# A change to a kernel

A Trainium2 kernel in raw Bass. Each change is traced through the code before it is run; then its result is given, and at the end why.

## The inputs

From the reference program:

~~~python
kernel_name = 'mk_prb_d1_jaxref_r4_a898a2'
~~~

The reference program's inputs, by name, type and shape:

~~~text
L0_attn_x: float32 [2, 1024, 1024]
L0_attn_wq: float32 [1024, 1024]
L0_attn_wk: float32 [1024, 1024]
L0_attn_wv: float32 [1024, 1024]
L0_attn_wo: float32 [1024, 1024]
L0_ffn_W_q: int32 [524288]
L0_ffn_scale: float32 [16384]
L0_ffn_zero: float32 [16384]
~~~

## The kernel

This version passes the check below. Parts that the changes do not touch are left out, as marked.

~~~python
from contextlib import ExitStack
import concourse.bass as bass
from concourse import mybir
F32 = mybir.dt.float32
F16 = mybir.dt.float16
I32 = mybir.dt.int32
ALU = mybir.AluOpType
ACT = mybir.ActivationFunctionType
AX = mybir.AxisListType
RMAX = bass.bass_isa.ReduceOp.max
P = 128
B, S, D = 2, 1024, 1024
H, HD = 32, 32
TOK = B * S
IC = D // P
TT = TOK // P
QT = S // P
PAIRS = B * H
GROUP = 64
NG = D // GROUP
# ... lines 21 to 35 left out
CW = CHUNK * UNIT * P
# ... lines 37 to 50 left out
def wait(eng, sem, value):
    if isinstance(value, int) and value <= 0:
        return
    eng.wait_ge(sem, value)
def held(eng, value):
    return value if isinstance(value, int) else eng.snap(value)
def build(nc, x, wq, wk, wv, wo, w_packed, w_scale, w_zero, cos_t, sin_t, out):
# ... lines 58 to 62 left out
    x_tiles = x.rearrange("b (t p) d -> (b t) p d", p=P)
    out_tiles = out.rearrange("b (t p) d -> (b t) p d", p=P)
    with ExitStack() as whole:
        def sb(ctx, name, shape, dt):
            return ctx.enter_context(nc.sbuf_tensor(name, shape, dt))
        def sem(name):
            return whole.enter_context(nc.semaphore(name))
        banks = [whole.enter_context(nc.psum_tensor(f"bank{i}", [P, 512], F32)) for i in range(8)]
# ... lines 71 to 73 left out
        w_up = sb(whole, "w_up", [P, 5], F32)
# ... lines 75 to 78 left out
        xnT_h = sb(whole, "xnT_h", [P, IC, TOK], F16)
        xnT_l = sb(whole, "xnT_l", [P, IC, TOK], F16)
        def pow2_scales(dve, chain, c0, c1):
            cs = slice(c0, c1)
# ... lines 83 to 89 left out
        with step1:
            GT = 4
            w_raw = sb(step1, "w_raw", [P, IC, D], F32)
            wv_h = sb(step1, "wv_h", [P, IC, D], F16)
            wv_l = sb(step1, "wv_l", [P, IC, D], F16)
            xt = sb(step1, "xt", [P, 2, GT, D], F32)
            xh = sb(step1, "xh", [P, 2, D], F16)
            xl = sb(step1, "xl", [P, 2, D], F16)
            stats = sb(step1, "stats", [P, GT, 2, 6], F32)
            mv = sb(step1, "mv", [P, GT, 2], F32)
            sd = sb(step1, "sd", [P, GT], F32)
            ve = sb(step1, "ve", [P, GT], F32)
            rstd = sb(step1, "rstd", [P, GT], F32)
            tmp = sb(step1, "tmp", [P, GT], F32)
            shift = sb(step1, "shift", [P, GT], F32)
            v_st = sb(step1, "v_st", [P, 2, H, GT * VW], F16)
            wmx = sb(step1, "wmx", [P, 16], F32)
            s_id = sem("ident_ready")
            s_wv = [sem(f"wv_loaded{c}") for c in range(4)]
            s_bg = [sem(f"weight_loaded{c}") for c in range(4)]
            s_x = [sem(f"x_loaded{k}") for k in range(2)]
            s_chain = sem("dve_small_done")
            s_wmax = sem("wv_max_ready")
            s_wall = sem("wv_max_all_ready")
            s_wup = sem("wv_scale_ready")
            s_wh = sem("wv_high_ready")
            s_wl = sem("wv_low_ready")
            s_var = sem("variance_ready")
            s_sd = sem("deviation_ready")
            s_rs = sem("rstd_ready")
            s_xn = sem("xn_ready")
            s_xh = sem("xn_high_ready")
            s_xl = sem("xn_low_ready")
            s_tr = sem("xn_transposed")
            s_th = sem("xnT_high_stored")
            s_tl = sem("xnT_low_stored")
            s_v = sem("v_product_ready")
            s_vh = sem("v_high_ready")
            s_vl = sem("v_low_ready")
            s_vw = [sem(f"v_written{k}") for k in range(2)]
            s_bgm = sem("weight_slab_reduced")
            s_all4 = sem("weight_max_all_ready")
            NT1 = TT // GT
            slabs = [(w, c) for w in (wq, wk, wo) for c in range(4)]
            slab_view = [w.rearrange("(c p) n -> p c n", p=P)[:, 2 * c:2 * c + 2, :] for w, c in slabs]
            with nc.Block("norm_v") as block:
# ... lines 136 to 145 stand in the diff
                        if n >= 4:
# ... lines 147 to 155 stand in the diff
                    pool.wait_ge(s_id, 1)
                    pool.affine_select(out=ident[:], in_=ident[:], compare_op=ALU.not_equal, fill=1.0, base=0,
                                       pattern=[[-1, P]], channel_multiplier=1).then_inc(s_id, 1)
                    for k in range(2):
                        for h in range(GT):
                            pool.memset(v_st[:, k, :, (h + 1) * VW - 1:(h + 1) * VW], 1.0).then_inc(s_id, 1)
                    pool.wait_ge(s_wmax, 1)
                    pool.partition_all_reduce(w_absmax[:, 2:3], wmx[:, 4:5], P, RMAX).then_inc(s_wall, 1)
                    for it in range(NT1):
                        wait(pool, s_vh, 8 * (it + 1))
                        wait(pool, s_vl, 8 * (it + 1))
                        if it == 0:
                            pool.wait_ge(s_id, 2 + 2 * GT)
                        pool.dma_start(v_scr[it // 2, :, it % 2].rearrange("h p c -> p h c"), v_st[:, it % 2]).then_inc(s_vw[it % 2], 16)
                    pool.wait_ge(s_bgm, 13)
                    pool.partition_all_reduce(wmx[:, 13:16], wmx[:, 13:16], P, RMAX).then_inc(s_all4, 1)
                    for k in range(2):
# ... lines 173 to 181 stand in the diff
                            k, r = (t // GT) % 2, t % GT
                            if t >= 2 * GT and n == 0 and r == 0:
                                wait(act, s_vw[k], 16)
# ... lines 185 to 205 stand in the diff
                    done = [0]
                    def chain(ins):
# ... lines 208 to 218 stand in the diff
                        chain(nc.vector.tensor_copy(tmp[:, 0:1], w_up[:, 2:3]))
                        nc.vector.tensor_copy(tmp[:, 1:2], w_up[:, 2:3]).then_inc(s_wup, 1)
                        for c in range(IC):
                            dve.wait_ge(s_wh, c + 1)
                            nc.vector.scalar_tensor_tensor(wv_l[:, c, :], w_raw[:, c, :], w_up[:, 2:3], wv_h[:, c, :],
                                                           ALU.mult, ALU.subtract).then_inc(s_wl, 1)
                    def v_low(t):
                        for n in range(2):
                            dve.wait_ge(s_vh, 2 * t + n + 1)
                            k, r = (t // GT) % 2, t % GT
                            nc.vector.scalar_tensor_tensor(
                                v_st[:, k, 16 * n:16 * n + 16, r * VW + HD:r * VW + 2 * HD],
                                banks[4 + 2 * (t % 2) + n][:].rearrange("p (h d) -> p h d", d=HD), V_SCALE,
                                v_st[:, k, 16 * n:16 * n + 16, r * VW:r * VW + HD],
                                ALU.mult, ALU.subtract).then_inc(s_vl, 1)
                    slab = [0]
                    def slab_max():
                        n = slab[0]
                        if n < 12:
                            slab[0] += 1
# ... lines 239 to 245 stand in the diff
                                ins = nc.vector.bn_stats(stats[:, r, k, :], xt[:, it % 2, r, 512 * k:512 * k + 512])
                        chain(ins)
# ... lines 248 to 255 stand in the diff
                        chain(nc.vector.reciprocal(rstd[:], sd[:]))
                        chain(nc.vector.tensor_tensor(tmp[:], ve[:], rstd[:], ALU.mult))
                        chain(nc.vector.tensor_tensor(tmp[:], tmp[:], rstd[:], ALU.mult))
                        chain(nc.vector.tensor_scalar(tmp[:], tmp[:], -0.5, 1.5, ALU.mult, ALU.add))
                        chain(nc.vector.tensor_scalar(tmp[:], tmp[:], XN_SCALE, None, ALU.mult))
                        chain(nc.vector.tensor_tensor(rstd[:], rstd[:], tmp[:], ALU.mult))
# ... lines 262 to 282 stand in the diff
                        ins = nc.vector.tensor_reduce(wmx[:, 13 + w:14 + w], wmx[:, 4 * w:4 * w + 4], AX.X, ALU.max)
                    ins.then_inc(s_bgm, 1)
                    dve.wait_ge(s_all4, 1)
                    for src, dst in ((13, 0), (14, 1), (15, 3)):
                        chain(nc.vector.tensor_copy(w_absmax[:, dst:dst + 1], wmx[:, src:src + 1]))
                    pow2_scales(dve, chain, 0, 2)
                    pow2_scales(dve, chain, 3, 4)
                    chain(nc.vector.tensor_tensor(exp_scale[:], w_down[:, 0:1], w_down[:, 1:2], ALU.mult))
                    chain(nc.vector.tensor_scalar(exp_scale[:], exp_scale[:], 1.0 / (QK_SCALE * XN_SCALE) ** 2,
                                                  float(HD) ** -0.5, ALU.mult, ALU.mult))
                    chain(nc.vector.tensor_tensor(attn_scale[:], w_down[:, 2:3], w_down[:, 3:4], ALU.mult))
                    chain(nc.vector.tensor_scalar(attn_scale[:], attn_scale[:], 1.0 / (V_SCALE * XN_SCALE), None, ALU.mult))
                @block.tensor
# ... lines 296 to 304 stand in the diff
                            wait(pe, s_vl, 2 * (t - 2) + n + 1)
# ... lines 306 to 311 stand in the diff
                                ins = pe.matmul(acc[:], lo, wv_h[:, c, cols], start=False, stop=(c == IC - 1))
                            ins.then_inc(s_v, 1)
                    for t in range(TT):
                        for part, ready, read, bank in ((xh, s_xh, s_th, 0), (xl, s_xl, s_tl, 1)):
                            pe.wait_ge(ready, t + 1)
                            wait(pe, read, t - 1)
                            dst = banks[bank + 2 * (t % 2)][:].bitcast(F16)
                            for c in range(IC):
                                ins = pe.transpose(dst[:, c * P:(c + 1) * P], part[:, t % 2, c * P:(c + 1) * P], ident[:])
                            ins.then_inc(s_tr, 1)
                        if t >= 1:
                            v_product(t - 1)
                    v_product(TT - 1)
        step2 = ExitStack()
        with step2:
            HG = 8
            NGRP = H // HG
            raw = sb(step2, "qk_raw", [P, 2, IC, 256], F32)
            wh = sb(step2, "qk_wh", [P, 2, IC, 2, P], F16)
            wl = sb(step2, "qk_wl", [P, 2, IC, 2, P], F16)
            cosb = sb(step2, "cosb", [P, S], F32)
            sinb = sb(step2, "sinb", [P, S], F32)
            prod = sb(step2, "prod", [P, 2, 4, 512], F32)
# ... lines 335 to 338 left out
            s_raw = [sem(f"qk_weight_loaded{k}") for k in range(2)]
            s_qwh = sem("qk_weight_high")
            s_qwl = sem("qk_weight_low")
            s_ps = sem("qk_product_ready")
# ... lines 343 to 347 left out
            TC = TOK // 512
            CH = 2 * TC
            with nc.Block("qk") as block:
                @block.sync
                def _(sp):
# ... lines 353 to 355 left out
                    def load(g):
                        for w in range(2):
                            if not isinstance(g, int) or g > 0:
                                wait(sp, s_qwl, 2 * (g - 1) + w + 1)
                            sp.dma_start(raw[:, w], views[w][:, :, bass.ds(g * 256, 256)]).then_inc(s_raw[w], 16)
                    load(0)
                    with sp.Fori(1, NGRP) as g:
                        load(g)
                def chunk_out(eng, g, w, tc, part, ab, src):
                    scr = q_scr if w == 0 else k_scr
                    dst = scr[tc // 2, :, part, 16 * ab:16 * ab + 16, 512 * (tc % 2):512 * (tc % 2) + 512]
                    return eng.dma_start(dst[bass.ds(g * HG, HG)].rearrange("h i s -> h i s"), src)
                @block.gpsimd
                def _(pool):
                    def group(g):
                        for w in range(2):
                            for tc in range(TC):
                                m = w * TC + tc
                                k = m % 2
                                n = g * CH + m
                                wait(pool, s_pr, n + 1)
                                if m >= 2 or not isinstance(g, int):
                                    wait(pool, s_rl, 2 * (n - 1))
                                nc.gpsimd.tensor_tensor(rot[:, k, 0], prod[:, k, 0], prod[:, k, 1], ALU.subtract).then_inc(s_rot, 1)
                                nc.gpsimd.tensor_tensor(rot[:, k, 1], prod[:, k, 2], prod[:, k, 3], ALU.add).then_inc(s_rot, 1)
                    group(0)
                    with pool.Fori(1, NGRP) as g:
# ... lines 383 to 398 stand in the diff
                                n = g * CH + m
                                for ab in range(2):
                                    wait(act, s_rot, 2 * n + ab + 1)
                                    if ab == 0 and (m >= 2 or not first):
                                        wait(act, s_st[k], 64 * (g * (CH // 2) + m // 2))
                                    act.activation(rh[:, k, ab], rot[:, k, ab], ACT.Copy).then_inc(s_rh, 1)
                                wait(act, s_rl, 2 * (n + 1))
                                wait(act, s_rh, 2 * (n + 1))
# ... lines 407 to 432 stand in the diff
                            wait(dve, s_ps, n + 1)
                            if m >= 2 or not first:
                                wait(dve, s_rot, 2 * (n - 1))
                            s0 = 512 * (m % 2)
                            c, s = cosb[:, s0:s0 + 512], sinb[:, s0:s0 + 512]
                            even, odd = banks[2 * k][:], banks[2 * k + 1][:]
                            nc.vector.tensor_tensor(prod[:, k, 0], even, c, ALU.mult)
                            nc.vector.tensor_tensor(prod[:, k, 1], odd, s, ALU.mult)
                            nc.vector.tensor_tensor(prod[:, k, 2], even, s, ALU.mult)
                            nc.vector.tensor_tensor(prod[:, k, 3], odd, c, ALU.mult).then_inc(s_pr, 1)
                        def low(m):
                            k = m % 2
                            n = g * CH + m
                            for ab in range(2):
                                wait(dve, s_rh, 2 * n + ab + 1)
# ... lines 448 to 460 stand in the diff
                        first = isinstance(g, int)
                        for w in range(2):
                            wait(pe, s_qwh, 4 * g + 2 * w + 2)
                            wait(pe, s_qwl, 2 * g + w + 1)
                            for tc in range(TC):
                                m = w * TC + tc
                                k = m % 2
                                n = g * CH + m
                                if m >= 2 or not first:
                                    wait(pe, s_pr, n - 1)
                                for ab in range(2):
                                    acc = banks[2 * k + ab]
                                    for c in range(IC):
                                        hi = xnT_h[:, c, 512 * tc:512 * tc + 512]
                                        lo = xnT_l[:, c, 512 * tc:512 * tc + 512]
                                        pe.matmul(acc[:], wh[:, w, c, ab], hi, start=(c == 0), stop=False)
                                        pe.matmul(acc[:], wh[:, w, c, ab], lo, start=False, stop=False)
                                        ins = pe.matmul(acc[:], wl[:, w, c, ab], hi, start=False, stop=(c == IC - 1))
                                ins.then_inc(s_ps, 1)
                    group(0)
                    with pe.Fori(1, NGRP) as g:
                        group(g)
        step3_to_5(nc, whole, sb, sem, banks, ident, xnT_h, xnT_l, w_absmax, w_up, w_down, pow2_scales,
                   exp_scale, attn_scale, ffn_scale, q_scr, k_scr, v_scr, y_scr, o_scr, x_tiles, out_tiles,
                   wo, w_packed, w_scale, w_zero)
def step3_to_5(nc, whole, sb, sem, banks, ident, xnT_h, xnT_l, w_absmax, w_up, w_down, pow2_scales,
               exp_scale, attn_scale, ffn_scale, q_scr, k_scr, v_scr, y_scr, o_scr, x_tiles, out_tiles,
               wo, w_packed, w_scale, w_zero):
    wfT_h = sb(whole, "wfT_h", [P, IC, D], F16)
    wfT_l = sb(whole, "wfT_l", [P, IC, D], F16)
    step3 = ExitStack()
    with step3:
# ... lines 493 to 513 left out
        with nc.Block("unpack") as block:
# ... lines 515 to 527 left out
            def _(act):
                act.wait_ge(s_fu, 1)
                for t in range(OT):
                    wait(act, s_ft, 2 * (t - 1))
                    act.activation(wf_h[:, t % 2], wf[:, t], ACT.Copy, scale=w_up[:, 4:5]).then_inc(s_fh, 1)
                    act.wait_ge(s_ft, 2 * t + 1)
                    act.activation(wfT_h[:, :, t * P:(t + 1) * P],
                                   banks[2 * (t % 2)][:].bitcast(F16).rearrange("p (c s) -> p c s", s=P),
                                   ACT.Copy).then_inc(s_fth, 1)
            @block.vector
            def _(dve):
                done = [0]
                def chain(ins):
                    done[0] += 1
                    ins.then_inc(s_fc, 1)
                    dve.wait_ge(s_fc, done[0])
                dve.wait_ge(s_zs, 32)
                for t in range(OT):
# ... lines 546 to 551 left out
                    scale = zs[:, 1, t, :].unsqueeze(2).to_broadcast([P, NG, GROUP])
                    pairs = wf[:, t].rearrange("p (g m a) -> p a g m", g=NG, a=2)
                    for a in range(2):
                        ins = nc.vector.tensor_tensor(pairs[:, a], nib[:, k, a].rearrange("p (g m) -> p g m", g=NG), zero,
# ... lines 556 to 560 left out
                nc.vector.tensor_reduce(fmx[:, OT:OT + 1], fmx[:, 0:OT], AX.X, ALU.max).then_inc(s_fm, 1)
                dve.wait_ge(s_fa, 1)
                pow2_scales(dve, chain, 4, 5)
                nc.vector.tensor_scalar(ffn_scale[:], w_down[:, 4:5], 1.0 / XN_SCALE, None, ALU.mult).then_inc(s_fu, 1)
                for t in range(OT):
                    dve.wait_ge(s_fh, t + 1)
                    wait(dve, s_ft, 2 * (t - 1))
                    nc.vector.scalar_tensor_tensor(wf_l[:, t % 2], wf[:, t], w_up[:, 4:5], wf_h[:, t % 2],
                                                   ALU.mult, ALU.subtract).then_inc(s_fl, 1)
# ... lines 570 to 574 left out
            def _(pe):
                for t in range(OT):
                    for part, ready, read, bank in ((wf_h, s_fh, s_fth, 0), (wf_l, s_fl, s_ftl, 1)):
# ... lines 578 to 580 left out
                        for c in range(IC):
                            ins = pe.transpose(dst[:, c * P:(c + 1) * P], part[:, t % 2, c * P:(c + 1) * P], ident[:])
                        ins.then_inc(s_ft, 1)
    step4 = ExitStack()
    with step4:
        KR = 3 * HD
# ... lines 587 to 607 left out
        POOL_W = 10 * P
# ... lines 609 to 647 left out
        with nc.Block("attention") as block:
            @block.sync
            def _(sp):
# ... lines 651 to 674 left out
                def ffn_half(i, hf):
                    cs = slice(512 * hf, 512 * hf + 512)
                    last = i if hf == 0 else held(sp, i - 1)
# ... lines 678 to 680 left out
                    if store:
                        wait(sp, s_fe, 2 * last + hf + 1)
                    for what in (("load", "store") if hf == 0 else ("store", "load")):
                        if what == "store" and store:
                            sp.dma_start(y_scr[bass.ds(last, 1), :, cs].rearrange("a p c -> (a p) c"),
                                         y_st[:, cs]).then_inc(s_yw[hf], 16)
# ... lines 687 to 693 left out
                sp.dma_start(xf[:, 0:512], x_tiles[0, :, 0:512]).then_inc(s_xf[0], 16)
# ... lines 695 to 722 left out
            def _(pool):
# ... lines 724 to 736 left out
                def group_low(i):
                    wait(pool, s_oh, i)
                    nc.gpsimd.tensor_tensor(o_l[:], o32[:].rearrange("p t h d -> p (t h d)"), o_h[:],
                                            ALU.subtract).then_inc(s_ol, 1)
                def body(i, first, last):
                    for j in range(4):
                        n = 4 * i + j
                        for c in range(CHUNKS):
                            if c == 2 and j == 1 and not first:
                                group_low(i)
                            cs = slice((c + 1) * CW - POOL_W, (c + 1) * CW)
# ... lines 748 to 751 left out
                            nc.gpsimd.tensor_tensor(p_l[:, j % 2, cs], p32[:, cs], p_h[:, j % 2, cs],
                                                    ALU.subtract).then_inc(s_lop, 1)
# ... lines 754 to 756 left out
            def _(act):
                def copy_rows(i, j):
# ... lines 759 to 762 left out
                    act.activation(mT[:, j % 2, :], turn_bank[0:2 * QT].bitcast(F16)[:, 0:P], ACT.Copy).then_inc(s_mcp, 1)
                def copy_pv(i, j, half):
# ... lines 765 to 768 left out
                    act.activation(c32[:, 4 * half:4 * half + 4, :].rearrange("p t c -> p (t c)"),
                                   turn_bank[:, 0:4 * VW], ACT.Copy).then_inc(s_c, 1)
                def group_high(i):
                    wait(act, s_norm, 4 * i)
                    act.activation(o_h[:], o32[:].rearrange("p t h d -> p (t h d)"), ACT.Copy).then_inc(s_oh, 1)
                def group_out(i, part):
# ... lines 775 to 777 left out
                    act.activation(oT_s[:, part], turn_bank[:].bitcast(F16), ACT.Copy).then_inc((s_oth, s_otl)[part], 1)
                copy_rows(0, 0)
                def body(i, first, last):
                    for j in range(4):
                        n = 4 * i + j
                        def exps(u):
# ... lines 784 to 792 left out
                            act.activation(p32[:, 512 * u:512 * u + 512], b_bank[u % 3][:], ACT.Exp,
                                           scale=exp_scale[:]).then_inc(s_exp, 1)
                        def high(c):
# ... lines 796 to 798 left out
                            act.activation(p_h[:, j % 2, c * CW:(c + 1) * CW], p32[:, c * CW:(c + 1) * CW],
                                           ACT.Copy).then_inc(s_hi, 1)
# ... lines 801 to 829 left out
            def _(dve):
                dve.wait_ge(s_const, 7)
                def seg_max(i, j, s):
# ... lines 833 to 836 left out
                    nc.vector.tensor_reduce(mx[:, k0 // 512, t:t + 1], src, AX.X, ALU.max).then_inc(s_max, 1)
# ... lines 838 to 841 left out
                def max_high(i, j):
# ... lines 843 to 845 left out
                    nc.vector.tensor_scalar(m_row[:, 0:QT], row_max[:], -MAX_SCALE, None, ALU.mult).then_inc(s_mc, 1)
                def max_low(i, j):
                    n = 4 * i + j
                    wait(dve, s_mc, 2 * n + 2)
                    nc.vector.scalar_tensor_tensor(m_row[:, QT:2 * QT], row_max[:], -MAX_SCALE, m_row[:, 0:QT],
                                                   ALU.mult, ALU.subtract).then_inc(s_mr, 1)
# ... lines 852 to 855 left out
                def low(i, j, c):
                    n = 4 * i + j
                    cs = slice(c * CW, (c + 1) * CW - POOL_W)
# ... lines 859 to 862 left out
                    nc.vector.tensor_tensor(p_l[:, j % 2, cs], p32[:, cs], p_h[:, j % 2, cs], ALU.subtract).then_inc(s_lo, 1)
                def sum_parts(i, j):
                    wait(dve, s_c, 2 * (4 * i + j) + 2)
                    nc.vector.reciprocal(rsum[:], c32[:, :, 2 * HD])
                    nc.vector.tensor_tensor(osum[:], c32[:, :, 0:HD], c32[:, :, HD:2 * HD], ALU.add).then_inc(s_nc, 1)
                def normalise(i, j):
# ... lines 869 to 871 left out
                    nc.vector.tensor_tensor(o32[:, :, j % 4, :], osum[:], rsum[:].unsqueeze(2).to_broadcast([P, QT, HD]),
                                            ALU.mult).then_inc(s_norm, 1)
                def ffn_add(i, hf):
                    cs = slice(512 * hf, 512 * hf + 512)
# ... lines 876 to 878 left out
                    nc.vector.scalar_tensor_tensor(y_st[:, cs], ffn_bank[:], ffn_scale[:], xf[:, cs],
                                                   ALU.mult, ALU.add).then_inc(s_fe, 1)
# ... lines 881 to 926 left out
            def _(pe):
                pe.wait_ge(s_const, 7)
                def segment(i, j, s):
# ... lines 930 to 934 left out
                    ins = pe.matmul(a_bank[s % 3][:, 0:w], q_st[0:KR, k, t * P:(t + 1) * P], k_st[0:KR, k, k0:k0 + w],
                                    start=True, stop=not diagonal)
                    if diagonal:
                        ins = pe.matmul(a_bank[s % 3][:, w - P:w], neg_id[:], past[:, 0], start=False, stop=True)
                    ins.then_inc(s_a, 1)
                def unit(i, j, u):
# ... lines 941 to 945 left out
                    for col, kt, t, tiles in unit_runs(u):
                        diagonal = t == kt
                        ins = pe.matmul(acc[:, col:col + tiles * P], k_st[0:KR + 2, k, kt * P:(kt + 1) * P],
                                        q_st[0:KR + 2, k, t * P:(t + tiles) * P], start=True, stop=not diagonal)
                        if diagonal:
                            ins = pe.matmul(acc[:, col:col + P], neg_id[:], past[:, 1], start=False, stop=True)
                    ins.then_inc(s_b, 1)
                def pv(i, j, t, turn_before):
# ... lines 954 to 968 left out
                    for kt in range(t + 1):
# ... lines 970 to 972 left out
                        ins = pe.matmul(acc, p_l[:, j % 2, at:at + P], v, start=False, stop=(kt == t))
                    ins.then_inc(s_pv, 1)
# ... lines 975 to 979 left out
                def transpose_group(i, part, turn_sem, turn):
# ... lines 981 to 983 left out
                    for t in range(QT):
                        ins = pe.transpose(turn_bank[:].bitcast(F16)[:, t * P:(t + 1) * P], src[:, t * P:(t + 1) * P], ident[:])
                    ins.then_inc(s_ot, 1)
                def ffn(i, j):
# ... lines 988 to 990 left out
                    for c in range(4 * (j % 2), 4 * (j % 2) + 4):
                        at = bass.ds(i * P, P)
                        cs = slice(512 * hf, 512 * hf + 512)
                        pe.matmul(ffn_bank[:], xnT_h[:, c, at], wfT_h[:, c, cs], start=(c == 0), stop=False)
                        pe.matmul(ffn_bank[:], xnT_h[:, c, at], wfT_l[:, c, cs], start=False, stop=False)
                        ins = pe.matmul(ffn_bank[:], xnT_l[:, c, at], wfT_h[:, c, cs], start=False, stop=(c == IC - 1))
                        yield
                    if j % 2 == 1:
                        ins.then_inc(s_f, 1)
# ... lines 1000 to 1035 left out
    with step5:
# ... lines 1037 to 1050 left out
        with nc.Block("project") as block:
            @block.sync
            def _(sp):
# ... lines 1054 to 1073 left out
                for k in range(2):
                    sp.wait_ge(s_out[k], 16 * TT // 2)
            @block.scalar
            def _(act):
                for c in range(IC):
                    act.wait_ge(s_wo[c // 2], 16)
                    act.activation(wo_h[:, c, :], wo_raw[:, c, :], ACT.Copy, scale=w_up[:, 3:4]).then_inc(s_woh, 1)
            @block.vector
            def _(dve):
                for c in range(IC):
                    dve.wait_ge(s_woh, c + 1)
                    nc.vector.scalar_tensor_tensor(wo_l[:, c, :], wo_raw[:, c, :], w_up[:, 3:4], wo_h[:, c, :],
                                                   ALU.mult, ALU.subtract).then_inc(s_wol, 1)
                def body(i, first):
                    for k in range(2):
                        t = 2 * i + k
                        for n in range(2):
                            cs = slice(512 * n, 512 * n + 512)
# ... lines 1092 to 1096 left out
                            nc.vector.scalar_tensor_tensor(y_out[:, k, cs], banks[2 * k + n][:], attn_scale[:],
                                                           y_in[:, k, cs], ALU.mult, ALU.add).then_inc(s_add, 1)
# ... lines 1099 to 1102 left out
            def _(pe):
                pe.wait_ge(s_woh, IC)
                pe.wait_ge(s_wol, IC)
                for c in range(4):
                    pe.wait_ge(s_oT[c], 32)
                def body(i, first):
                    for k in range(2):
                        t = 2 * i + k
                        for n in range(2):
# ... lines 1112 to 1114 left out
                            cs = slice(512 * n, 512 * n + 512)
                            at = bass.ds(t * P, P)
                            for c in range(IC):
                                pe.matmul(acc[:], oT[0][:, c, at], wo_h[:, c, cs], start=(c == 0), stop=False)
                                pe.matmul(acc[:], oT[0][:, c, at], wo_l[:, c, cs], start=False, stop=False)
                                ins = pe.matmul(acc[:], oT[1][:, c, at], wo_h[:, c, cs], start=False, stop=(c == IC - 1))
                            ins.then_inc(s_op, 1)
# ... lines 1122 to 1146 left out
~~~

## The check

Each version is built for the chip and then run in the instruction-level simulator with its race detector on. The run must end, and the outputs must be finite and agree with the reference within bounds. A version can fail by a data race, a semaphore race, a deadlock, NaN or inf, wrong values, a read of memory that it has not written, or a refusal by the build. The simulator fills memory that was never written with NaN and refuses most reads of bytes that still belong to an earlier tile.

## Change 1, to the kernel above

~~~diff
--- before.py
+++ after.py
@@ -136,10 +136,12 @@
                 @block.sync
                 def _(sp):
                     wv_view = wv.rearrange("(c p) n -> p c n", p=P)
+                    def load_x(it):
+                        sp.dma_start(xt[:, it % 2], x_tiles[GT * it:GT * it + GT].rearrange("t p d -> p t d")).then_inc(s_x[it % 2], 16)
+                    load_x(0)
                     for c in range(4):
                         sp.dma_start(w_raw[:, 2 * c:2 * c + 2, :], wv_view[:, 2 * c:2 * c + 2, :]).then_inc(s_wv[c], 16)
-                    for k in range(2):
-                        sp.dma_start(xt[:, k], x_tiles[GT * k:GT * k + GT].rearrange("t p d -> p t d")).then_inc(s_x[k], 16)
+                    load_x(1)
                     wait(sp, s_wh, IC)
                     wait(sp, s_wl, IC)
                     for n in range(12):
@@ -147,9 +149,9 @@
                             wait(sp, s_bgm, n - 3)
                         sp.dma_start(w_raw[:, 2 * (n % 4):2 * (n % 4) + 2, :], slab_view[n]).then_inc(s_bg[n % 4], 16)
                         if n % 6 == 5:
-                            k = n // 6
-                            wait(sp, s_xl, GT * (k + 1))
-                            sp.dma_start(xt[:, k], x_tiles[GT * (k + 2):GT * (k + 3)].rearrange("t p d -> p t d")).then_inc(s_x[k], 16)
+                            it = n // 6
+                            wait(sp, s_xl, GT * (it + 1))
+                            load_x(it + 2)
                 @block.gpsimd
                 def _(pool):
                     pool.memset(ident[:], 0.0).then_inc(s_id, 1)
@@ -173,9 +175,6 @@
                         wait(pool, s_vw[k], 32)
                 @block.scalar
                 def _(act):
-                    act.wait_ge(s_wup, 1)
-                    for c in range(IC):
-                        act.activation(wv_h[:, c, :], w_raw[:, c, :], ACT.Copy, scale=w_up[:, 2:3]).then_inc(s_wh, 1)
                     def v_high(t):
                         for n in range(2):
                             wait(act, s_v, 2 * t + n + 1)
@@ -185,21 +184,29 @@
                             act.activation(v_st[:, k, 16 * n:16 * n + 16, r * VW:r * VW + HD],
                                            banks[4 + 2 * (t % 2) + n][:].rearrange("p (h d) -> p h d", d=HD),
                                            ACT.Copy, scale=V_SCALE).then_inc(s_vh, 1)
-                    for it in range(NT1):
-                        act.wait_ge(s_var, it + 1)
-                        act.activation(sd[:], ve[:], ACT.Sqrt).then_inc(s_sd, 1)
-                        act.wait_ge(s_rs, it + 1)
-                        for r in range(GT):
-                            t = it * GT + r
-                            wait(act, s_tr, 2 * (t - 1))
-                            act.activation(xh[:, t % 2], xt[:, it % 2, r], ACT.Identity, bias=shift[:, r:r + 1],
-                                           scale=rstd[:, r:r + 1]).then_inc(s_xh, 1)
-                            act.wait_ge(s_tr, 2 * t + 1)
-                            act.activation(xnT_h[:, :, t * P:(t + 1) * P],
-                                           banks[0 + 2 * (t % 2)][:].bitcast(F16).rearrange("p (c s) -> p c s", s=P),
-                                           ACT.Copy).then_inc(s_th, 1)
-                            if t >= 1:
-                                v_high(t - 1)
+                    def x_high(t):
+                        it, r = t // GT, t % GT
+                        if r == 0:
+                            act.wait_ge(s_var, it + 1)
+                            act.activation(sd[:], ve[:], ACT.Sqrt).then_inc(s_sd, 1)
+                            act.wait_ge(s_rs, it + 1)
+                        wait(act, s_tr, 2 * (t - 2) + 1)
+                        act.activation(xh[:, t % 2], xt[:, it % 2, r], ACT.Identity, bias=shift[:, r:r + 1],
+                                       scale=rstd[:, r:r + 1]).then_inc(s_xh, 1)
+                    x_high(0)
+                    x_high(1)
+                    act.wait_ge(s_wup, 1)
+                    for c in range(IC):
+                        act.activation(wv_h[:, c, :], w_raw[:, c, :], ACT.Copy, scale=w_up[:, 2:3]).then_inc(s_wh, 1)
+                    for t in range(TT):
+                        act.wait_ge(s_tr, 2 * t + 1)
+                        act.activation(xnT_h[:, :, t * P:(t + 1) * P],
+                                       banks[0 + 2 * (t % 2)][:].bitcast(F16).rearrange("p (c s) -> p c s", s=P),
+                                       ACT.Copy).then_inc(s_th, 1)
+                        if t + 2 < TT:
+                            x_high(t + 2)
+                        if t >= 1:
+                            v_high(t - 1)
                     v_high(TT - 1)
                 @block.vector
                 def _(dve):
@@ -208,11 +215,6 @@
                         done[0] += 1
                         ins.then_inc(s_chain, 1)
                         dve.wait_ge(s_chain, done[0])
-                    for c in range(4):
-                        dve.wait_ge(s_wv[c], 16)
-                        chain(nc.vector.tensor_reduce(wmx[:, c:c + 1], w_raw[:, 2 * c:2 * c + 2, :], AX.XY, ALU.max,
-                                                      apply_absolute_value=True))
-                    nc.vector.tensor_reduce(wmx[:, 4:5], wmx[:, 0:4], AX.X, ALU.max).then_inc(s_wmax, 1)
                     def split_wv():
                         dve.wait_ge(s_wall, 1)
                         pow2_scales(dve, chain, 2, 3)
@@ -239,7 +241,7 @@
                             dve.wait_ge(s_bg[n % 4], 16 * (n // 4 + 1))
                             nc.vector.tensor_reduce(wmx[:, n:n + 1], w_raw[:, 2 * (n % 4):2 * (n % 4) + 2, :], AX.XY,
                                                     ALU.max, apply_absolute_value=True).then_inc(s_bgm, 1)
-                    for it in range(NT1):
+                    def statistics(it):
                         dve.wait_ge(s_x[it % 2], 16 * (it // 2 + 1))
                         for r in range(GT):
                             for k in range(2):
@@ -248,8 +250,6 @@
                         for r in range(GT):
                             ins = nc.vector.bn_aggr(mv[:, r, :], stats[:, r, :, :].rearrange("p a b -> p (a b)"))
                         chain(ins)
-                        if it == 0:
-                            split_wv()
                         nc.vector.tensor_scalar(ve[:], mv[:, :, 1], EPS, None, ALU.add).then_inc(s_var, 1)
                         dve.wait_ge(s_var, it + 1)
                         dve.wait_ge(s_sd, it + 1)
@@ -262,21 +262,35 @@
                         chain(nc.vector.tensor_tensor(tmp[:], mv[:, :, 0], rstd[:], ALU.mult))
                         nc.vector.tensor_scalar(shift[:], tmp[:], -1.0, None, ALU.mult).then_inc(s_rs, 1)
                         dve.wait_ge(s_rs, it + 1)
-                        for r in range(GT):
-                            t = it * GT + r
-                            dve.wait_ge(s_xh, t + 1)
-                            chain(nc.vector.tensor_scalar(xt[:, it % 2, r], xt[:, it % 2, r], rstd[:, r:r + 1],
-                                                          shift[:, r:r + 1], ALU.mult, ALU.add))
-                            wait(dve, s_tr, 2 * (t - 1))
-                            nc.vector.tensor_tensor(xl[:, t % 2], xt[:, it % 2, r], xh[:, t % 2],
-                                                    ALU.subtract).then_inc(s_xl, 1)
-                            dve.wait_ge(s_tr, 2 * t + 2)
-                            nc.vector.tensor_copy(xnT_l[:, :, t * P:(t + 1) * P],
-                                                  banks[1 + 2 * (t % 2)][:].bitcast(F16).rearrange("p (c s) -> p c s", s=P)
-                                                  ).then_inc(s_tl, 1)
-                            if t >= 1:
-                                v_low(t - 1)
-                            slab_max()
+                    def x_low(t):
+                        it, r = t // GT, t % GT
+                        dve.wait_ge(s_xh, t + 1)
+                        chain(nc.vector.tensor_scalar(xt[:, it % 2, r], xt[:, it % 2, r], rstd[:, r:r + 1],
+                                                      shift[:, r:r + 1], ALU.mult, ALU.add))
+                        wait(dve, s_tr, 2 * (t - 1))
+                        nc.vector.tensor_tensor(xl[:, t % 2], xt[:, it % 2, r], xh[:, t % 2],
+                                                ALU.subtract).then_inc(s_xl, 1)
+                    statistics(0)
+                    x_low(0)
+                    x_low(1)
+                    for c in range(4):
+                        dve.wait_ge(s_wv[c], 16)
+                        chain(nc.vector.tensor_reduce(wmx[:, c:c + 1], w_raw[:, 2 * c:2 * c + 2, :], AX.XY, ALU.max,
+                                                      apply_absolute_value=True))
+                    nc.vector.tensor_reduce(wmx[:, 4:5], wmx[:, 0:4], AX.X, ALU.max).then_inc(s_wmax, 1)
+                    split_wv()
+                    for t in range(TT):
+                        dve.wait_ge(s_tr, 2 * t + 2)
+                        nc.vector.tensor_copy(xnT_l[:, :, t * P:(t + 1) * P],
+                                              banks[1 + 2 * (t % 2)][:].bitcast(F16).rearrange("p (c s) -> p c s", s=P)
+                                              ).then_inc(s_tl, 1)
+                        if t + 2 < TT:
+                            if (t + 2) % GT == 0:
+                                statistics((t + 2) // GT)
+                            x_low(t + 2)
+                        if t >= 1:
+                            v_low(t - 1)
+                        slab_max()
                     v_low(TT - 1)
                     dve.wait_ge(s_bgm, 12)
                     for w in range(3):
@@ -296,9 +310,6 @@
                 def _(pe):
                     pe.wait_ge(s_id, 2)
                     def v_product(t):
-                        if t == 0:
-                            pe.wait_ge(s_wh, IC)
-                            pe.wait_ge(s_wl, IC)
                         pe.wait_ge(s_th, t + 1)
                         pe.wait_ge(s_tl, t + 1)
                         for n in range(2):
@@ -306,6 +317,9 @@
                             acc = banks[4 + 2 * (t % 2) + n]
                             cols = slice(512 * n, 512 * n + 512)
                             for c in range(IC):
+                                if t == 0 and n == 0:
+                                    pe.wait_ge(s_wh, c + 1)
+                                    pe.wait_ge(s_wl, c + 1)
                                 hi, lo = xnT_h[:, c, t * P:(t + 1) * P], xnT_l[:, c, t * P:(t + 1) * P]
                                 pe.matmul(acc[:], hi, wv_h[:, c, cols], start=(c == 0), stop=False)
                                 pe.matmul(acc[:], hi, wv_l[:, c, cols], start=False, stop=False)
@@ -383,16 +397,19 @@
                         group(g)
                 @block.scalar
                 def _(act):
-                    def group(g):
-                        first = isinstance(g, int)
+                    def split(g, w):
+                        wait(act, s_raw[w], 16 * (g + 1))
+                        wait(act, s_ps, (g - 1) * CH + (w + 1) * TC)
+                        for ab in range(2):
+                            act.activation(wh[:, w, :, ab, :], raw[:, w].rearrange("p c (m a) -> p a c m", a=2)[:, ab],
+                                           ACT.Copy, scale=w_up[:, w:w + 1]).then_inc(s_qwh, 1)
+                    def group(g, last=False):
+                        first = isinstance(g, int) and g == 0
                         for w in range(2):
-                            wait(act, s_raw[w], 16 * (g + 1))
-                            if not first:
-                                wait(act, s_ps, (g - 1) * CH + (w + 1) * TC)
-                            for ab in range(2):
-                                act.activation(wh[:, w, :, ab, :], raw[:, w].rearrange("p c (m a) -> p a c m", a=2)[:, ab],
-                                               ACT.Copy, scale=w_up[:, w:w + 1]).then_inc(s_qwh, 1)
-                        for w in range(2):
+                            if w == 0:
+                                split(g, 1)
+                            elif not last:
+                                split(g + 1, 0)
                             for tc in range(TC):
                                 m = w * TC + tc
                                 k = m % 2
@@ -407,26 +424,28 @@
                                 for part, src in ((0, rh), (1, rl)):
                                     for ab in range(2):
                                         chunk_out(act, g, w, tc, part, ab, src[:, k, ab]).then_inc(s_st[k], 16)
+                    split(0, 0)
                     group(0)
-                    with act.Fori(1, NGRP) as g:
+                    with act.Fori(1, NGRP - 1) as g:
                         group(g)
+                    group(NGRP - 1, last=True)
                     for k in range(2):
                         act.wait_ge(s_st[k], 64 * NGRP * CH // 2)
                 @block.vector
                 def _(dve):
-                    def group(g):
-                        first = isinstance(g, int)
+                    def split(g, w):
+                        for ab in range(2):
+                            wait(dve, s_qwh, 4 * g + 2 * w + ab + 1)
+                            for c4 in range(2):
+                                cs = slice(4 * c4, 4 * c4 + 4)
+                                ins = nc.vector.scalar_tensor_tensor(
+                                    wl[:, w, cs, ab, :], raw[:, w, cs].rearrange("p c (m a) -> p a c m", a=2)[:, ab],
+                                    w_up[:, w:w + 1], wh[:, w, cs, ab, :], ALU.mult, ALU.subtract)
+                        ins.then_inc(s_qwl, 1)
+                    def group(g, last=False):
+                        first = isinstance(g, int) and g == 0
                         if first:
                             dve.wait_ge(s_tab, 32)
-                        for w in range(2):
-                            for ab in range(2):
-                                wait(dve, s_qwh, 4 * g + 2 * w + ab + 1)
-                                for c4 in range(2):
-                                    cs = slice(4 * c4, 4 * c4 + 4)
-                                    ins = nc.vector.scalar_tensor_tensor(
-                                        wl[:, w, cs, ab, :], raw[:, w, cs].rearrange("p c (m a) -> p a c m", a=2)[:, ab],
-                                        w_up[:, w:w + 1], wh[:, w, cs, ab, :], ALU.mult, ALU.subtract)
-                            ins.then_inc(s_qwl, 1)
                         def rotate(m):
                             k = m % 2
                             n = g * CH + m
@@ -448,13 +467,19 @@
                                 nc.vector.tensor_tensor(rl[:, k, ab], rot[:, k, ab], rh[:, k, ab],
                                                         ALU.subtract).then_inc(s_rl, 1)
                         for m in range(CH):
+                            if m == 0:
+                                split(g, 1)
+                            if m == TC and not last:
+                                split(g + 1, 0)
                             rotate(m)
                             if m >= 1:
                                 low(m - 1)
                         low(CH - 1)
+                    split(0, 0)
                     group(0)
-                    with dve.Fori(1, NGRP) as g:
+                    with dve.Fori(1, NGRP - 1) as g:
                         group(g)
+                    group(NGRP - 1, last=True)
                 @block.tensor
                 def _(pe):
                     def group(g):
~~~

### Trace

1. The hunks, in order.
 - sync: `load_x(it)`; x tile 0 goes before the `wv` slabs, tile 1 after; later loads use `it = n // 6`. Touches `xt`, `s_x`, `s_wv`, `s_xl`.
 - scalar, norm_v: the `wv_h` loop moves after `x_high(0)`, `x_high(1)`. `x_high(t + 2)` runs ahead of `v_high(t - 1)`, and its wait becomes `wait(act, s_tr, 2 * (t - 2) + 1)`. Touches `xh`, `sd`, `wv_h`, banks 0 and 2.
 - vector, norm_v: `statistics`, `x_low` and the `wv` maximum are reordered, with x_low two tiles ahead. Touches `xl`, `xt`, `tmp`, `wmx`, `xnT_l`.
 - tensor, norm_v: the `s_wh`/`s_wl` waits become per slab.
 - scalar, qk: `split(g, w)`, with `split(g + 1, 0)` at `w == 1`; the last group is peeled. Touches `wh`, `s_qwh`.
 - vector, qk: the same for `wl`, `s_qwl`, with `split(g + 1, 0)` at `m == TC`.

2. x loads. TT = 16 and GT = 4, so NT1 = 4. At n = 5, `it` = 0: wait s_xl >= 4, then load_x(2) into slot 0. At n = 11, `it` = 1: wait s_xl >= 8, then load_x(3) into slot 1. All scalar and vector reads of the old slot precede those s_xl counts. The two increments of s_x[0] are apart, because `statistics(0)` has waited for 16 before s_xl can reach 4. Could the sync queue starve the vector engine? Slab n = 5 needs s_bgm >= 2, given at t = 1; load_x(2) is first needed at t = 6. Slab n = 11 needs s_bgm >= 8, given at t = 7; load_x(3) is needed at t = 10. This closes.

3. Statistics scratch. `statistics(1)` runs at t = 2, after x_low(3) has waited s_xh >= 4, so the scalar engine has finished with the old `rstd` and `shift`. `split_wv` writes `tmp[:, 0:2]` after `dve.wait_ge(s_rs, it + 1)` of statistics(0). Its second copy carries s_wup, which the scalar engine must see before s_wh, and the vector engine waits for s_wh. `wmx[:, 4:5]` is read by gpsimd before s_wall, which precedes every slab_max. This closes.

4. Tensor slab waits. At t = 0, n = 0 each c waits s_wh and s_wl >= c + 1; by n = 1 all eight have been seen. The transposes for t = 0 and 1 need only ident, xh and xl. Startup does not stick: x_low(0) and x_low(1) need s_xh 1 and 2, and the s_tr arguments are zero or negative there.

5. The buffer `xh` has two slots and two readers: the transposes, and the vector subtract `nc.vector.tensor_tensor(xl[:, t % 2], xt[:, it % 2, r], xh[:, t % 2], ...)`. The old scalar wait was 2 * (t - 1), the xl transpose of tile t - 2, which implied s_xl and so a finished subtract. The new wait 2 * (t - 2) + 1 is met by the xh transpose alone. Does something else order the subtract of t - 2 before x_high(t)?
 - x_high(2) and x_high(3): they follow `act.wait_ge(s_wup, 1)`, which the vector engine gives after x_low(0) and x_low(1). Closed.
 - x_high(4): r = 0, so it waits s_var >= 2, given by statistics(1) after x_low(3). That also covers x_high(5). Closed.
 - x_high(6) writes xh slot 0, which x_low(4) reads. It runs in scalar trip t = 4, after s_tr >= 9, the transpose of xh(4).

6. What does s_tr = 9 imply? The tensor queue before it holds xl(3), which needs s_xl 4, and v_product(2), which needs `s_tl` 3 and s_vl 1 and 2. Then comes xh(4), which needs s_xh 5 and s_th 3. The vector order in trip t = 2 is: store xnT_l (s_tl = 3), statistics(1), x_low(4), v_low(1). So s_tl 3 comes before x_low(4), and s_vl 2 belongs to v_low(0) in trip 1. The scalar engine's last s_v wait before x_high(6) is v_high(2), satisfied by v_product(2). s_rs >= 2 also precedes x_low(4). No count the scalar engine has met depends on s_xl = 5. The read of `xh[:, 0]` by x_low(4) and its overwrite by x_high(6) are therefore unordered. x_high(7) against x_low(5) is the same: s_tr 11 requires xl(4) and s_tl 4, both before x_low(5). The engines are independent processors linked only by semaphores, as the Trainium skill's architecture overview states, so no queue order helps. In likely timing the subtract finishes first, but nothing makes it so.

7. The other waits of this block. xl slot: x_low(t) waits 2 * (t - 1), the xl transpose of t - 2, correct. Banks 0 to 3 are guarded by s_th and s_tl >= t - 1. Banks 4 to 7 are guarded by s_vl, and v_low follows v_high through s_vh. These close.

8. qk counts. TC = 4, CH = 8, NGRP = 4. The s_qwh order (0,0), (0,1), (1,0) gives 2, 4, 6, matching `4 * g + 2 * w + ab + 1`. Before `wh` slot 0 is rewritten for group 1, the scalar engine waits s_ps >= 0 * 8 + 4, the end of the w = 0 products. The vector engine writes `wl` only after s_qwh. These buffers close.

9. qk ordering between scalar and vector. In group 0 the scalar engine's w = 0 ends at m = 3 with `wait(act, s_rl, 2 * (n + 1))`, that is s_rl >= 8, which needs low(3). Only then does it reach `split(g + 1, 0)` and raise s_qwh to 5. The vector engine at m = 3 does rotate(3) and low(2). At m = 4 it runs `split(1, 0)` first, waiting s_qwh >= 4 + 0 + 0 + 1 = 5; low(3) comes after that split and rotate(4). Scalar waits for low(3), and vector waits for the scalar split. Neither moves: s_qwh stays at 4 and s_rl at 6. This is a cycle on every schedule.

10. Ranking. Two faults stand. The missing order on `xh` lies in norm_v, is absent on every schedule, and is met at tile 6 by a detector that judges by semaphore order. The qk cycle is certain to stop the run, but it is reached only after norm_v has finished. The forecast is a data race reported in norm_v; should the detector see only actual overlap, the hang in qk follows instead.

Verdict before the run: it fails with a data race (chance of passing: 2 in 100).

### Result

The version failed with a data race.

~~~text
RaceCondition: Single-core race (core 0)
WRITE(xh) without proper synchronization with prior op READ(xh) which is DVE instruction #79, but this WRITE is only synchronized with DVE instructions through #77.
Prior Instruction I-417 : DVE TensorTensor wait:S[xn_transposed]>=6 out=[dt.float16@xl_set:[[2048, 128], [1, 1024]]] in=[dt.float32@xt_set+4096:[[8192, 128], [1, 1024]], dt.float16@xh_set:[[2048, 128], [1, 1024]]] op=AluOpType.subtract  update:S[xn_low_ready]++1
Current Instruction I-167 : ACT Activation wait:S[xn_transposed]>=9 out=[dt.float16@xh_set:[[2048, 128], [1, 1024]]] in=[dt.float32@xt_set+6144:[[8192, 128], [1, 1024]], dt.float32@shift_set+2:[[4, 128], [1, 1]], dt.float32@rstd_set+2:[[4, 128], [1, 1]], 0] func=ActivationFunctionType.Identity  update:S[xn_high_ready]++1
~~~

## Trying a fix

Steps 5 and 6 found this: I-417, DVE #79, waiting for 6, is `x_low(4)`'s subtract; I-167, waiting for 9, is `x_high(6)`, ordered only through #77. `s_xl >= t - 1` supplies the missing order. Step 9's cycle needs `low(3)` before `split(1, 0)`.

~~~diff
--- before.py
+++ after.py
@@ -192,4 +192,5 @@
                             act.wait_ge(s_rs, it + 1)
                         wait(act, s_tr, 2 * (t - 2) + 1)
+                        wait(act, s_xl, t - 1)
                         act.activation(xh[:, t % 2], xt[:, it % 2, r], ACT.Identity, bias=shift[:, r:r + 1],
                                        scale=rstd[:, r:r + 1]).then_inc(s_xh, 1)
@@ -470,9 +471,9 @@
                             if m == 0:
                                 split(g, 1)
-                            if m == TC and not last:
-                                split(g + 1, 0)
                             rotate(m)
                             if m >= 1:
                                 low(m - 1)
+                            if m == TC and not last:
+                                split(g + 1, 0)
                         low(CH - 1)
                     split(0, 0)
~~~

`x_high(6)` now waits for `s_xl` 5, the subtract of `x_low(4)`, which needs no later scalar work. In qk, `rotate(4)` needs only `split(g, 1)` and earlier products, and `low(3)` then releases the scalar split before vector waits for it. The semaphore totals stay the same. The remaining risk is a fault in the peeled loops or their register counts that the race stopped short of; the recounted waits close. Chance of passing: 88 in 100.

The patched version passed the check.

The pass fits both orders: the `xh` race is gone and qk finishes. The patch cures both; no run tested the qk hunk alone, and the patched version was not run on a chip. It gives up overlapping `x_high(t)` with `x_low(t - 2)`'s subtract. Restoring `2 * (t - 1)` would also serve.

The forecast's "`rotate(4)` needs only `split(g, 1)` and earlier products" is wrong: at g = 0 it waits s_ps >= 5, its own product, and s_rot >= 6.

## Why change 1 failed

The deciding rule, that only a semaphore orders two engines, is from the Trainium skill's architecture overview. Before the change, 2 * (t - 1) waited for the `xl` transpose of tile t - 2, which itself waits s_xl >= t - 1. In qk, both engines split at the head of each group, ahead of its products.

That page calls unsynced concurrent access a real hazard, so a chip could subtract the wrong tile's values; no run on a chip shows whether its timing exposes this.

The trace in hindsight. The forecast before the run was right; steps 5 and 6 decided it. The result settles step 10's doubt: the detector judged by synchronization, not by actual overlap.

Step 6's "In likely timing the subtract finishes first" is a guess that no run shows.

Step 9's cycle holds by the printed code, but no run showed the hang: the race came first, and the patched version already has `rotate(m)` and `low(m - 1)` before `split(g + 1, 0)`.

To carry over. When a wait on a double-buffered tile is moved from a later count to an earlier one, list every reader of the old slot, on each engine, and find the count that proves each finished. When splits are prefetched into a loop, check that no work which one engine needs before its own split stands behind the other engine's wait for that split.
